# A change to a kernel

A Trainium2 kernel in Tile for eight cores. Each change is traced through the code before it is run; then its result is given, and at the end why.

## The inputs

From the reference program:

~~~python
kernel_name = 'mk_conv_seq_d1_conv_nchw512_1da565'
_drawn_inputs = setup_float32
def setup_float32(seed: int = 0):
    np.random.seed(seed)
    _w = jnp.asarray
    def _rec_inputs():
        import jax
        import jax.numpy as jnp
        _gk = jax.random.key(0)
        x = 7.22e-05 + 1 * jax.random.normal(jax.random.fold_in(_gk, 1), (16, 512, 32, 32), jnp.float32)
        return x
    x = _rec_inputs()
    def _L0_conv_setup():
        import jax, jax.numpy as jnp
        import numpy as np
        NUM_HEADS = 8
        NUM_GROUPS = 32
        EPS = 1e-05
        def group_norm(x, w, b):
            B, C, H, W = x.shape
            xg = x.reshape(B, NUM_GROUPS, -1)
            mean = xg.mean(axis=-1, keepdims=True)
            var = xg.var(axis=-1, keepdims=True)
            xg = (xg - mean) * jax.lax.rsqrt(var + EPS)
            return xg.reshape(B, C, H, W) * w[None, :, None, None] + b[None, :, None, None]
        key = jax.random.key(0)
        ks = jax.random.split(key, 3)
        B, C, H, W = (16, 512, 32, 32)
        x = jax.random.normal(ks[0], (B, C, H, W), dtype=jnp.float32)
        norm_w = jnp.ones((C,), jnp.float32)
        norm_b = jnp.zeros((C,), jnp.float32)
        qkv_w = jax.random.normal(ks[1], (3 * C, C), dtype=jnp.float32) * C ** (-0.5)
        qkv_b = jnp.zeros((3 * C,), jnp.float32)
        proj_w = jax.random.normal(ks[2], (C, C), dtype=jnp.float32) * C ** (-0.5)
        proj_b = jnp.zeros((C,), jnp.float32)
        return {'x': x, 'norm_w': norm_w, 'norm_b': norm_b, 'qkv_w': qkv_w, 'qkv_b': qkv_b, 'proj_w': proj_w, 'proj_b': proj_b}
    _L0_conv_all = _L0_conv_setup()
    _L0_conv_in = {k: v for k, v in _L0_conv_all.items() if k in ('norm_w', 'norm_b', 'qkv_w', 'qkv_b', 'proj_w', 'proj_b', )}
    del _L0_conv_all
    return {
        "x": x,
        "L0_conv_norm_w": _L0_conv_in["norm_w"],
        "L0_conv_norm_b": _L0_conv_in["norm_b"],
        "L0_conv_qkv_w": _L0_conv_in["qkv_w"],
        "L0_conv_qkv_b": _L0_conv_in["qkv_b"],
        "L0_conv_proj_w": _L0_conv_in["proj_w"],
        "L0_conv_proj_b": _L0_conv_in["proj_b"],
    }
def setup_float32(seed=0):
    import zlib
    import numpy as np
    out = dict(_drawn_inputs(seed))
    spreads = {'L0_conv_norm_w': (1.0, 0.2),
     'L0_conv_norm_b': (0.0, 0.1),
     'L0_conv_qkv_b': (0.0, 0.1),
     'L0_conv_proj_b': (0.0, 0.1)}
    factors = {}
    for name, (base, spread) in spreads.items():
        noise = np.random.default_rng([zlib.crc32(name.encode()), seed]).standard_normal(out[name].shape)
        drawn = base * np.exp(spread * noise) if base else spread * noise
        out[name] = jnp.asarray(drawn.astype(out[name].dtype))
    for name, factor in factors.items():
        out[name] = (out[name] * factor).astype(out[name].dtype)
    return out
def setup_inputs():
    return {k: jnp.asarray(v).astype(jnp.bfloat16) for k, v in setup_float32(0).items()}
~~~

## The kernel

This version passes the check below.

~~~python
import contextlib
import numpy as np
from concourse import bass, mybir
from concourse.libnrt import (
    PhysicalAddress,
    get_dma_mask_from_physical,
    logical_to_physical_core_id,
)
BF = mybir.dt.bfloat16
F32 = mybir.dt.float32
I32 = mybir.dt.int32
ALU = mybir.AluOpType
ACTF = mybir.ActivationFunctionType
ENG = mybir.EngineType
X = mybir.AxisListType.X
XY = mybir.AxisListType.XY
NB = 2
C = 512
L = 1024
NH = 8
SCALE = 0.125
EPS = 1e-5
QC = 256
SHIFT = 40.0
R_LO, R_HI = 1e-30, 1e30
def input_shard_spec():
    return {"x": (("core_a", "core_b", "hbm"), None, None, None)}
@contextlib.contextmanager
def _tile(t):
    yield t
def _route(arm):
    lg = arm.logical % 128
    rank = lg % 8
    dst = logical_to_physical_core_id(lg - rank, arm.node_id_4, trn_type="TRN2")
    return rank, PhysicalAddress.from_phys(dst), get_dma_mask_from_physical(arm.pa.phys, dst)
def kernel(tc, ins, outs):
    nc = tc.nc
    out = outs[0]
    chunks = [
        (0, 0, 512, 0, 4), (0, 512, 512, 0, 2), (0, 512, 512, 2, 4), (1, 0, 512, 0, 2),
        (1, 0, 512, 2, 4), (1, 512, 256, 0, 2), (1, 512, 256, 2, 4), (1, 768, 256, 0, 1),
        (1, 768, 256, 2, 3), (1, 768, 256, 1, 2), (1, 768, 256, 3, 4),
    ]
    nch = len(chunks)
    recv = [
        nc.dram_tensor(f"recv{j}", [8, o1 - o0, 128, n], BF)
        for j, (_, _, n, o0, o1) in enumerate(chunks * 2)
    ]
    near = range(nch - 7, nch)
    ident_np = np.eye(128, dtype=mybir.dt.np(BF))
    grp_np = np.kron(np.eye(8), np.full((16, 16), 1.0 / 16)).astype(np.float32)
    cst_np = np.concatenate([ident_np, grp_np.view(ident_np.dtype)], axis=1)
    cst_d = nc.inline_tensor(np.ascontiguousarray(cst_np), name="cst_tab")
    with (
        tc.tile_pool(name="const", bufs=1) as const,
        tc.tile_pool(name="pp", bufs=8) as ppool,
        tc.tile_pool(name="work", bufs=2) as work,
        tc.sbuf_pool(name="flags", bufs=1) as fpool,
        tc.tile_pool(name="ps_s", bufs=2, space=bass.MemoryType.PSUM) as ps_s,
        tc.tile_pool(name="ps_av", bufs=1, space=bass.MemoryType.PSUM) as ps_av,
        tc.tile_pool(name="ps_o", bufs=2, space=bass.MemoryType.PSUM) as ps_o,
        _tile(fpool.tile([128, 8, 16], F32, name="gath")) as gath,
        _tile([
            fpool.tile([128, 8, chunks[j][4] - chunks[j][3], chunks[j][2]], BF, name=f"near{j}")
            for j in near
        ]) as recv_near,
        tc.collective(
            replica_groups=[list(range(8))],
            shared_outs=[r[:] for r in recv] + [r[:] for r in recv_near] + [gath[:]],
            sems=nch + 2,
        ) as cc,
    ):
        xt = [const.tile([128, 4, L], BF, name=f"x{b}") for b in range(NB)]
        wq = const.tile([128, 12, C], BF, name="wq")
        wp = const.tile([128, 4, C], BF, name="wp")
        xv = ins["x"].rearrange("b (t p) h w -> b p t (h w)", p=128)
        wv = ins["L0_conv_qkv_w"].rearrange("(s t p) c -> p s t c", p=128, s=3)
        wq4 = wq[:].rearrange("p (s t) c -> p s t c", s=3)
        prow = const.tile([24, 128], BF, name="prow")
        cst = const.tile([128, 384], BF, name="cst")
        ident = cst[:, 0:128]
        grp = cst[:, 128:384].bitcast(F32)
        nc.sync.dma_start(out=xt[0][:, 0, :], in_=xv[0, :, 0, :])
        nc.scalar.dma_start(out=xt[0][:, 1, :], in_=xv[0, :, 1, :])
        nc.sync.dma_start(out=xt[0][:, 2, :], in_=xv[0, :, 2, :])
        nc.scalar.dma_start(out=xt[0][:, 3, :], in_=xv[0, :, 3, :])
        nc.sync.dma_start(out=cst[:], in_=cst_d[:])
        for nm, r0, nr in (
            ("L0_conv_norm_w", 12, 4),
            ("L0_conv_norm_b", 16, 4),
            ("L0_conv_qkv_b", 0, 12),
            ("L0_conv_proj_b", 20, 4),
        ):
            nc.gpsimd.dma_start(
                out=prow[r0 : r0 + nr, :], in_=ins[nm].rearrange("(r c) -> r c", c=128)
            )
        vbias = const.tile([128, C], BF, name="vbias")
        nc.gpsimd.dma_start(
            out=vbias[:], in_=ins["L0_conv_qkv_b"][2 * C : 3 * C].partition_broadcast(128)
        )
        nc.sync.dma_start(out=wq4[:, 0:2, 0, :], in_=wv[:, 0:2, 0, :])
        nc.sync.dma_start(out=wq4[:, 0:2, 1, :], in_=wv[:, 0:2, 1, :])
        nc.sync.dma_start(out=wq4[:, 0:2, 2, :], in_=wv[:, 0:2, 2, :])
        nc.sync.dma_start(out=wq4[:, 0:2, 3, :], in_=wv[:, 0:2, 3, :])
        nc.sync.dma_start(out=wq4[:, 2, :, :], in_=wv[:, 2, :, :])
        nc.sync.dma_start(out=xt[1][:], in_=xv[1])
        wpv = ins["L0_conv_proj_w"].rearrange("(i r) (t j s) -> t j r i s", r=32, j=4, s=32)
        for t in range(4):
            for j in range(4):
                nc.sync.dma_start(
                    out=wp[32 * j : 32 * j + 32, t, :].rearrange("r (i s) -> r i s", s=32),
                    in_=wpv[t, j],
                )
        warm = const.tile([128, 8], F32, name="warm")
        nc.vector.memset(warm[:], 0.0)
        nc.scalar.activation(warm[:], warm[:], ACTF.Exp)
        idle = const.tile([128, 512], BF, name="idle")
        nc.vector.memset(idle[:], 1.0)
        nhalf = const.tile([128, 4], F32, name="nhalf")
        nc.vector.memset(nhalf[:], -0.5)
        par = const.tile([128, 24], F32, name="par")
        wqT = const.tile([128, 4, 3 * C], BF, name="wqT")
        wpT = const.tile([128, 4, C], BF, name="wpT")
        hT = [const.tile([128, 4, L], BF, name=f"h{b}") for b in range(NB)]
        qT = [const.tile([128, 4, L], BF, name=f"q{b}") for b in range(NB)]
        kT = [const.tile([128, 4, L], BF, name=f"k{b}") for b in range(NB)]
        vt = [const.tile([128, 8, NH, 65], BF, name=f"v{b}") for b in range(NB)]
        on = [const.tile([128, 8, C], BF, name="on0")[:], wq[:, 0:8, :]]
        oT = hT
        rinv = [const.tile([128, 8, 4, 2], F32, name=f"rinv{b}") for b in range(NB)]
        touch = const.tile([128, 1], F32, name="touch")
        cnt = const.tile([128, NB], BF, name="cnt")
        ones = const.tile([128, 128], BF, name="ones")
        nc.gpsimd.memset(ones[:], 1.0)
        mine = const.tile([128, 16], F32, name="mine")
        pbias = par[:, 20:24]
        raw = [wp[:].rearrange("p t c -> p (t c)"), wq[:, 8:12, :].rearrange("p t c -> p (t c)")]
        used = [0, 0]
        stage = []
        for j, (b, _, nn, o0, o1) in enumerate(chunks):
            k, size = int(nn == 512), (o1 - o0) * nn
            if b == 0:
                stage.append(const.tile([128, o1 - o0, nn], BF, name=f"stage{j}"))
            else:
                flat = raw[k][:, used[k] : used[k] + size]
                stage.append(flat.rearrange("p (t n) -> p t n", t=o1 - o0))
                used[k] += size
        for b in range(NB):
            nc.gpsimd.memset(vt[b][:, :, :, 64:65], 1.0)
        def prep_params():
            ptb = first_ps[:, 1, :].bitcast(BF)
            nc.tensor.transpose(ptb[:, 0:24], prow[:], ident[0:24, 0:24])
            nc.vector.tensor_copy(par[:], ptb[:, 0:24])
        def w_transpose(src, dst, ots, eng, pt=None):
            if pt is None:
                pt = ps_o.tile([128, 512], F32, name="o")[:]
            ptb = pt.bitcast(BF).rearrange("p (t c o) -> p t c o", t=len(ots), c=4)
            for t, ot in enumerate(ots):
                for ct in range(4):
                    nc.tensor.transpose(
                        ptb[:, t, ct, :], src[:, ot, ct * 128 : ct * 128 + 128], ident
                    )
            for t, ot in enumerate(ots):
                o0 = ot * 128
                if eng == 0:
                    nc.vector.tensor_copy(dst[:, :, o0 : o0 + 128], ptb[:, t])
                else:
                    nc.scalar.copy(dst[:, :, o0 : o0 + 128], ptb[:, t])
        st = [const.tile([128, 4, 2, 6], F32, name=f"st{b}") for b in range(NB)]
        mv = [const.tile([128, 4, 2], F32, name=f"mv{b}") for b in range(NB)]
        sab = [const.tile([128, 2, 4], F32, name=f"sab{b}") for b in range(NB)]
        def gn_stats(b, t, between=None):
            for k in range(2):
                nc.vector.bn_stats(st[b][:, t, k, :], xt[b][:, t, k * 512 : k * 512 + 512])
            if between is not None:
                between()
            nc.vector.bn_aggr(mv[b][:, t, :], st[b][:, t])
            m, v = mv[b][:, t, 0:1], mv[b][:, t, 1:2]
            nc.vector.tensor_scalar(v, m, m, v, ALU.mult, ALU.add)
        def gn_stats_act(b, t):
            scr = work.tile([128, L], BF, name="scr")
            nc.scalar.activation(
                scr[:], xt[b][:, t, :], ACTF.Identity, scale=1.0 / L, accum_out=mv[b][:, t, 0:1]
            )
            nc.scalar.activation(
                scr[:], xt[b][:, t, :], ACTF.Square, scale=L**-0.5, accum_out=mv[b][:, t, 1:2]
            )
        def gn_scale(b, eng):
            pg = ps_o.tile([128, 512], F32, name="o") if b else first_ps[:, 0, :]
            nc.tensor.matmul(
                pg[:, 0:8], grp, mv[b][:].rearrange("p a b -> p (a b)"), start=True, stop=True
            )
            gm = work.tile([128, 4, 2], F32, name="gm")
            nc.vector.tensor_copy(gm[:], pg[:, 0:8].rearrange("p (a b) -> p a b", a=4))
            sq2 = work.tile([128, 4], F32, name="sq2")
            eng.tensor_tensor(sq2[:], gm[:, :, 0], gm[:, :, 0], ALU.mult)
            var = work.tile([128, 4], F32, name="var")
            if eng is nc.vector:
                eng.scalar_tensor_tensor(
                    var[:], gm[:, :, 1], EPS, sq2[:], ALU.add, ALU.subtract
                )
                w_transpose(wq, wqT, (1, 5), 1)
                prep_params()
            else:
                eng.tensor_tensor(var[:], gm[:, :, 1], sq2[:], ALU.subtract)
                eng.tensor_scalar(var[:], var[:], EPS, None, ALU.add)
            rs = work.tile([128, 4], F32, name="rs")
            nc.gpsimd.tensor_tensor(rs[:], var[:], nhalf[:], ALU.pow)
            sa, sb = sab[b][:, 0, :], sab[b][:, 1, :]
            mw = work.tile([128, 4], F32, name="mw")
            eng.tensor_tensor(mw[:], gm[:, :, 0], par[:, 12:16], ALU.mult)
            ma = work.tile([128, 4], F32, name="ma")
            eng.tensor_tensor(ma[:], rs[:], mw[:], ALU.mult)
            eng.tensor_tensor(sa, rs[:], par[:, 12:16], ALU.mult)
            eng.tensor_tensor(sb, par[:, 16:20], ma[:], ALU.subtract)
        def gn_stats_both(b, t):
            scr = work.tile([128, L], BF, name="scr")
            nc.vector.tensor_scalar(
                scr[:], xt[b][:, t, :], 1.0 / L, 0.0, ALU.mult, ALU.add,
                accum_out=mv[b][:, t, 0:1],
            )
            scr = work.tile([128, L], BF, name="scr")
            nc.scalar.activation(
                scr[:], xt[b][:, t, :], ACTF.Square, scale=L**-0.5, accum_out=mv[b][:, t, 1:2]
            )
        def gn_apply(b, t, eng, ls=slice(0, L)):
            sa, sb = sab[b][:, 0, t : t + 1], sab[b][:, 1, t : t + 1]
            if eng is nc.scalar:
                nc.scalar.activation(
                    hT[b][:, t, ls], xt[b][:, t, ls], ACTF.Identity, scale=sa, bias=sb
                )
            else:
                eng.tensor_scalar(hT[b][:, t, ls], xt[b][:, t, ls], sa, sb, ALU.mult, ALU.add)
        def qk_piece(b, ot, half, eng=0, sl=None):
            sl = sl or slice(half * 512, half * 512 + 512)
            nn = sl.stop - sl.start
            def mms(ps, ct, rr):
                return [(ps[:, 0:nn], wqT[rr, ct, ot * 128 : ot * 128 + 128], hT[b][rr, ct, sl])]
            def evict(ps, eng=eng):
                dst = (qT[b] if ot < 4 else kT[b])[:, ot % 4, sl]
                ps = ps[:, 0:nn]
                if eng == 0:
                    nc.vector.tensor_scalar(dst, ps, par[:, ot : ot + 1], None, ALU.add)
                else:
                    nc.scalar.activation(dst, ps, ACTF.Identity, bias=par[:, ot : ot + 1])
            return mms, evict
        def v_piece(b, lt):
            def mms(ps, ct, rr):
                return [(ps, hT[b][rr, ct, lt * 128 : lt * 128 + 128], wqT[rr, ct, 1024:1536])]
            def evict(ps, eng=0):
                nc.vector.tensor_tensor(
                    vt[b][:, lt, :, 0:64], ps.rearrange("p (h d) -> p h d", h=NH),
                    vbias[:].rearrange("p (h d) -> p h d", h=NH), ALU.add,
                )
            return mms, evict
        def proj_piece(j, ots):
            b, l0, n, o0, _ = chunks[j]
            def mms(ps, ct, rr):
                return [
                    (
                        ps[:, k * n : k * n + n], wpT[rr, ct, ot * 128 : ot * 128 + 128],
                        oT[b][rr, ct, l0 : l0 + n],
                    )
                    for k, ot in enumerate(ots)
                ]
            def evict(ps):
                for k, ot in enumerate(ots):
                    proj_evict(j, ot, ps[:, k * n : k * n + n])
            return mms, evict
        def proj_evict(j, ot, ps):
            b, l0, n, o0, _ = chunks[j]
            nc.vector.scalar_tensor_tensor(
                stage[j][:, ot - o0, :], ps, pbias[:, ot : ot + 1], xt[b][:, ot, l0 : l0 + n],
                ALU.add, ALU.add,
            )
        ALL = slice(0, 128)
        ROWS = (slice(0, 64), slice(64, 128))
        def whole(*pieces):
            banks = [ps_o.tile([128, 512], F32, name="o")[:] for _ in pieces]
            for ct in range(4):
                for ps, (mms, _) in zip(banks, pieces):
                    for k, (o, w, m) in enumerate(mms(ps, ct, ALL)):
                        nc.tensor.matmul(
                            o, w, m, start=ct == 0 and k == 0, stop=ct == 3, skip_group_check=True
                        )
            for ps, (_, evict) in zip(banks, pieces):
                evict(ps)
        half_last = [0, 0]
        half_done = []
        def slot(piece, some=4):
            new = old = []
            if piece is not None:
                ps = ps_o.tile([128, 512], F32, name="o")[:]
                new = [(ct, k, t) for ct in range(4) for k, t in enumerate(piece[0](ps, ct, ROWS[0]))]
            last = 0
            if half_done:
                (mms, evict), ops, ct0 = half_done.pop()
                last = min(4, ct0 + some)
                old = [
                    (ct, k, t) for ct in range(ct0, last) for k, t in enumerate(mms(ops, ct, ROWS[1]))
                ]
            for k in range(max(len(new), len(old))):
                if k < len(new):
                    ct, kk, t = new[k]
                    nc.tensor.matmul(
                        *t, start=ct == 0 and kk == 0, stop=False, skip_group_check=True
                    )
                if k < len(old):
                    ct, kk, t = old[k]
                    nc.tensor.matmul(*t, start=False, stop=ct == 3, skip_group_check=True)
            if piece is not None:
                nc.vector.tensor_copy(touch[:], ps[:, 0:1])
                half_done.append((piece, ps, 0))
            if last == 4:
                evict(ops)
            elif last:
                half_done.append(((mms, evict), ops, last))
        def pair_whole(pieces):
            ps = ps_s.tile([128, 2, 512], F32, name="s")
            for j, (mms, evict) in enumerate(pieces):
                for ct in range(4):
                    for k, (o, w, m) in enumerate(mms(ps[:, j, :], ct, ALL)):
                        nc.tensor.matmul(
                            o, w, m, start=ct == 0 and k == 0, stop=ct == 3, skip_group_check=True
                        )
            for j, (mms, evict) in enumerate(pieces):
                evict(ps[:, j, :], 0)
        def o_transpose(b, lts, cts=range(4), pool=None):
            nl, n = len(lts), len(cts)
            if pool is None:
                pt = ps_o.tile([128, 512], F32, name="o")[:]
            else:
                name = "s" if pool is ps_s else "av"
                pt = pool.tile([128, 2, 512], F32, name=name)[:, 0, :]
            ptb = pt.bitcast(BF)[:, 0 : n * nl * 128].rearrange("p (c l) -> p c l", c=n)
            for k, ct in enumerate(cts):
                for i, lt in enumerate(lts):
                    nc.tensor.transpose(
                        ptb[:, k, i * 128 : i * 128 + 128],
                        on[b][:, lt, ct * 128 : ct * 128 + 128], ident,
                    )
            nc.vector.tensor_copy(
                oT[b][:, cts[0] : cts[0] + n, lts[0] * 128 : lts[0] * 128 + nl * 128], ptb
            )
        order = [
            (0, pr, half * 512 + qc * 256, 256)
            for half in range(2) for pr in range(4) for qc in range(2)
        ]
        order += [(1, pr, qc * 256, 256) for pr in range(4) for qc in range(2)]
        order += [(1, pr, qc * 256, 256) for qc in range(2, 4) for pr in range(4)]
        units = []
        for b, pr, q0, nq in order:
            nk = 512 // nq
            units += [(b, pr, q0, nq, k0, nk) for k0 in range(0, 8, nk)]
        ends = {}
        for j, (b, l0, nn, _, _) in enumerate(chunks):
            ends[j] = 1 + max(
                i for i, u in enumerate(units) if u[0] == b and l0 <= u[2] < l0 + nn
            )
        ptiles = {}
        acc = {}
        pending = []
        def finish_units():
            while pending:
                pending.pop(0)()
        def s_unit(i):
            b, pr, q0, nq, kt0, nk = units[i]
            ps = ps_s.tile([128, 2, 512], F32, name="s")
            for kk in range(nk):
                k0 = (kt0 + kk) * 128
                for h in range(2):
                    r = slice(64 * h, 64 * h + 64)
                    nc.tensor.matmul(
                        ps[:, h, kk * nq : kk * nq + nq],
                        kT[b][r, pr, k0 : k0 + 128],
                        qT[b][r, pr, q0 : q0 + nq],
                        start=kk == 0, stop=kk == nk - 1, skip_group_check=True,
                    )
            pt = ppool.tile([128, 2, 512], BF, name="p")
            nc.scalar.activation(pt[:], ps[:], ACTF.Exp, scale=SCALE, bias=-SHIFT)
            ptiles[i] = pt
        def av_unit(i):
            b, pr, q0, nq, kt0, nk = units[i]
            nt = nq // 128
            if kt0 == 0:
                if i == n - 8 // nk:
                    acc[b, pr, q0] = ps_s.tile([128, 2, 512], F32, name="s")
                else:
                    acc[b, pr, q0] = ps_av.tile([128, 2, 512], F32, name="av")
            av = acc[b, pr, q0]
            pt = ptiles.pop(i)
            if i >= n - 16 // nk:
                av_whole(i, av, pt)
                return
            for kk in range(nk):
                kt = kt0 + kk
                for qt in range(nt):
                    for h in range(2):
                        reg = (qt * 2 + h) * 65
                        for r in range(2):
                            rr = slice(64 * r, 64 * r + 64)
                            nc.tensor.matmul(
                                av[:, r, reg : reg + 65],
                                pt[rr, h, kk * nq + qt * 128 : kk * nq + qt * 128 + 128],
                                vt[b][rr, kt, 2 * pr + h, :],
                                start=kt == 0 and qt == 0 and h == 0,
                                stop=kt == 7, skip_group_check=True,
                            )
            if kt0 + nk == 8:
                w = nt * 130
                ta = work.tile([128, 260], F32, name="ta")
                sm = work.tile([128, 2, 2, 65], F32, name="sm")
                nc.vector.tensor_copy(ta[:, 0:w], av[:, 0, 0:w])
                nc.vector.tensor_tensor(
                    sm[:].rearrange("p a b c -> p (a b c)")[:, 0:w], av[:, 1, 0:w], ta[:, 0:w],
                    ALU.add,
                )
                pending.append(lambda: normalise(b, pr, q0, nt, sm[:, 0:nt]))
        def av_whole(i, av, pt):
            b, pr, q0, nq, kt0, nk = units[i]
            nt = nq // 128
            for kk in range(nk):
                kt = kt0 + kk
                for qt in range(nt):
                    for h in range(2):
                        reg = (qt * 2 + h) * 65
                        nc.tensor.matmul(
                            av[:, 0, reg : reg + 65],
                            pt[:, h, kk * nq + qt * 128 : kk * nq + qt * 128 + 128],
                            vt[b][:, kt, 2 * pr + h, :],
                            start=kt == 0 and qt == 0 and h == 0,
                            stop=kt == 7, skip_group_check=True,
                        )
            if kt0 + nk == 8:
                sums = av[:, 0, 0 : nt * 130].rearrange("p (a b c) -> p a b c", a=nt, b=2)
                pending.append(lambda: normalise(b, pr, q0, nt, sums))
        def normalise(b, pr, q0, nt, sums):
            lt = q0 // 128
            ri = rinv[b][:, lt : lt + nt, pr, :]
            nc.vector.reciprocal(ri, sums[:, :, :, 64])
            rb = ri.unsqueeze(3).to_broadcast([128, nt, 2, 64])
            nc.vector.tensor_tensor(
                on[b][:, lt : lt + nt, pr * 128 : pr * 128 + 128].rearrange(
                    "p a (b c) -> p a b c", b=2
                ),
                sums[:, :, :, 0:64], rb, ALU.mult,
            )
        def count_safe(b):
            r = rinv[b][:].rearrange("p a b c -> p (a b c)")
            g = work.tile([128, 64], F32, name="g")
            nc.vector.tensor_scalar(g[:], r, R_LO, None, ALU.is_ge)
            nc.vector.scalar_tensor_tensor(
                g[:], r, R_HI, g[:], ALU.is_le, ALU.mult, accum_out=cnt[:, b : b + 1]
            )
        def sum_safe():
            ps = ps_s.tile([128, 2, 512], F32, name="s")[:, 0, :]
            for b in range(NB):
                nc.tensor.matmul(
                    ps[:, 0:1], ones[:], cnt[:, b : b + 1], start=b == 0, stop=b == NB - 1
                )
            nc.vector.tensor_copy(mine[:], ps[:, 0:1].to_broadcast([128, 16]))
        def guarded(b, lt, h):
            rr, pr = slice(64 * (h % 2), 64 * (h % 2) + 64), h // 2
            ps = ps_s.tile([128, 2, 512], F32, name="s")
            sv = ps[:].rearrange("p a b -> p (a b)")
            for half in range(2):
                nc.tensor.matmul(
                    ps[:, half, :], qT[b][rr, pr, lt * 128 : lt * 128 + 128],
                    kT[b][rr, pr, half * 512 : half * 512 + 512], start=True, stop=True,
                )
            m = work.tile([128, 1], F32, name="m")
            nc.vector.reduce_max(m[:], sv, axis=X)
            nc.vector.tensor_scalar(m[:], m[:], -SCALE, None, ALU.mult)
            p = ppool.tile([128, 2, 512], BF, name="p")
            pv = p[:].rearrange("p a b -> p (a b)")
            nc.scalar.activation(pv, sv, ACTF.Exp, scale=SCALE, bias=m[:])
            pt = ppool.tile([128, 2, 512], BF, name="p")
            for half in range(2):
                po = ps_o.tile([128, 512], F32, name="o")
                pob = po[:].bitcast(BF)[:, 0:512]
                for k in range(4):
                    k0 = half * 512 + k * 128
                    nc.tensor.transpose(pob[:, k * 128 : k * 128 + 128], pv[:, k0 : k0 + 128], ident)
                nc.vector.tensor_copy(pt[:, half, :], pob)
            av = ps_av.tile([128, 2, 512], F32, name="av")
            for k in range(8):
                nc.tensor.matmul(
                    av[:, 0, 0:65], pt[:, k // 4, k % 4 * 128 : k % 4 * 128 + 128],
                    vt[b][:, k, h, :], start=k == 0, stop=k == 7,
                )
            ri = work.tile([128, 1], F32, name="ri")
            nc.vector.reciprocal(ri[:], av[:, 0, 64:65])
            nc.vector.tensor_scalar(
                on[b][:, lt, h * 64 : h * 64 + 64], av[:, 0, 0:64], ri[:], None, ALU.mult
            )
        work_items = []
        def add(rel, due, cost, fn):
            work_items.append((rel, due, cost, fn))
        QKV, PROJ, LATE, OTHER = range(4)
        for pr in range(1, 4):
            use = 8 * pr
            early = 4 if pr == 1 else 6
            add(0, use - early, QKV, qk_piece(0, 4 + pr, 0))
            add(0, use - early, QKV, qk_piece(0, pr, 0))
            if pr == 1:
                add(0, use - early + 2, OTHER, lambda: whole(qk_piece(0, 5, 1)))
            else:
                add(0, use - early + 2, QKV, qk_piece(0, 4 + pr, 1))
        for pr in range(4):
            add(0, 26 + 8 * pr, QKV, qk_piece(0, pr, 1))
        for pr in range(4):
            use = 64 + 8 * pr
            add(20, use - 6, QKV, qk_piece(1, 4 + pr, 0))
            add(20, use - 6, QKV, qk_piece(1, pr, 0))
            add(20, use - 4, QKV, qk_piece(1, 4 + pr, 1))
            add(20, 90 + 4 * pr, QKV, qk_piece(1, pr, 1))
        for lt in range(8):
            add(20, 64 + lt // 4 * 2, QKV, v_piece(1, lt))
        for j, (b, l0, nn, o0, o1) in enumerate(chunks[:-4]):
            rel = ends[j] + 2
            due = (58, 80, 84, 112, 112, 124, 124)[j]
            lts = range(l0 // 128, (l0 + nn) // 128)
            if b == 0:
                parts = [(16, range(2)), (0, range(2, 4))]
            elif nn == 512:
                parts = [(16, range(2)), (8, range(2, 3)), (0, range(3, 4))]
            else:
                parts = [(4, range(3)), (0, range(3, 4))]
            for early, cts in parts if o0 == 0 else ():
                add(
                    rel - early, due - 8 - early, OTHER,
                    lambda b=b, lts=lts, cts=cts: o_transpose(b, lts, cts),
                )
            step = 512 // nn
            for ot in range(o0, o1, step):
                piece = proj_piece(j, range(ot, ot + step))
                if b == 0:
                    add(rel, due, PROJ, piece)
                elif nn == 512:
                    add(rel, due, LATE, piece)
                else:
                    add(rel, due, OTHER, lambda piece=piece: whole(piece))
        b_last, l_last, n_last, _, _ = chunks[-1]
        lts_last = range(l_last // 128, (l_last + n_last) // 128)
        add(122, 124, OTHER, lambda: o_transpose(b_last, lts_last, range(2)))
        work_items.sort(key=lambda e: e[1])
        n = len(units)
        LAG = 4
        def run(e):
            work_items.remove(e)
            if e[2] == OTHER:
                e[3]()
            else:
                slot(e[3])
                half_last[:] = e[2], e[1]
        XS = (4, 6)
        def attention():
            for i in range(0, n + LAG, 2):
                if i < n:
                    s_unit(i)
                    if i in XS:
                        two = [e for e in work_items if e[0] <= i + 2 - LAG and e[2] == QKV][:2]
                        for e in two:
                            work_items.remove(e)
                        pair_whole([e[3] for e in two])
                    if i == n - 2:
                        av_unit(n - 6)
                        av_unit(n - 5)
                        finish_units()
                    s_unit(i + 1)
                if i == 64 + LAG:
                    count_safe(0)
                if i == 0:
                    wt = ps_av.tile([128, 2, 512], F32, name="av")
                    w_transpose(wq, wqT, (10, 11), 0, wt[:, 0, :])
                if i == 0:
                    whole(qk_piece(0, 0, 0, 1, slice(256, 512)))
                    whole(qk_piece(0, 4, 1))
                for t in {0: (0, 1), 2: (2,)}.get(i, ()):
                    gn_stats_act(1, t)
                if i < LAG:
                    for lt in range(2 * i, 2 * i + 4):
                        whole(v_piece(0, lt))
                        if lt == 5:
                            gn_stats(1, 3)
                    continue
                if i >= n:
                    break
                if i == n - 2:
                    continue
                av_unit(i - LAG)
                av_unit(i + 1 - LAG)
                if i == LAG:
                    gn_scale(1, nc.gpsimd)
                    for t in range(4):
                        gn_apply(1, t, nc.gpsimd)
                ready = [e for e in work_items if e[0] <= i + 2 - LAG]
                if ready:
                    run(ready[0])
                elif half_done and (half_last[0] == LATE or i >= half_last[1] + 2):
                    slot(None, 2)
                finish_units()
                if 8 <= i < 16:
                    nc.vector.transpose(wpT[:, i // 2 - 4, :], wp[:, i // 2 - 4, :])
            finish_units()
            while work_items:
                run(work_items[0])
            if half_done:
                slot(None)
            last_chunk()
        last_acc = []
        def last_proj(cts):
            ls = slice(l_last, l_last + n_last)
            if not last_acc:
                for k in range(2):
                    ps = ps_o.tile([128, 512], F32, name="o")
                    last_acc.extend(ps[:, h * n_last : (h + 1) * n_last] for h in range(2))
            for ct in cts:
                for ot in (0, 2, 1, 3):
                    if ct < 4:
                        w, m = wpT[:, ct, ot * 128 : ot * 128 + 128], oT[b_last][:, ct, ls]
                    else:
                        w, m = ident, xt[b_last][:, ot, ls]
                    nc.tensor.matmul(
                        last_acc[ot], w, m, start=ct == 0 and ot % 2 == 0, stop=ct == 3,
                        skip_group_check=True,
                    )
        def last_chunk():
            av_unit(n - 4)
            av_unit(n - 3)
            last_proj((0,))
            o_transpose(b_last, lts_last, range(2, 3), ps_s)
            av_unit(n - 2)
            av_unit(n - 1)
            last_proj((1,))
            finish_units()
            count_safe(1)
            last_proj((2,))
            o_transpose(b_last, lts_last, range(3, 4), ps_av)
            last_proj((4,))
            sum_safe()
            last_proj((3,))
            for k, ot in enumerate((0, 2, 1, 3)):
                dst, bias = stage[nch - 4 + k][:, 0, :], pbias[:, ot : ot + 1]
                if ot < 2:
                    nc.vector.tensor_scalar(dst, last_acc[ot], bias, None, ALU.add)
                else:
                    nc.scalar.activation(dst, last_acc[ot], ACTF.Identity, bias=bias)
        with tc.manual_schedule(engines={ENG.PE, ENG.Activation, ENG.DVE}):
            wake = ps_av.tile([128, 2, 512], F32, name="av")
            for k in range(14):
                nc.tensor.matmul(wake[:, 0, :], idle[:, 0:128], idle[:], start=True, stop=True)
            gn_stats_act(0, 1)
            gn_stats(0, 0)
            gn_stats(0, 2, lambda: gn_stats_both(0, 3))
            w_transpose(wq, wqT, (0, 4), 1)
            first_ps = ps_s.tile([128, 2, 512], F32, name="s")
            gn_scale(0, nc.vector)
            w_transpose(wq, wqT, (2, 6), 1)
            for t in range(4):
                gn_apply(0, t, nc.vector, slice(0, 512))
            w_transpose(wq, wqT, (3, 7), 1, ps_s.tile([128, 2, 512], F32, name="s")[:, 0, :])
            whole(qk_piece(0, 4, 0, 1), qk_piece(0, 0, 0, 0, slice(0, 256)))
            wv = ps_av.tile([128, 2, 512], F32, name="av")
            w_transpose(wq, wqT, (8, 9), 0, wv[:, 0, :])
            for t in range(4):
                gn_apply(0, t, nc.vector, slice(512, L))
            attention()
        total = sum(
            bin(get_dma_mask_from_physical(
                logical_to_physical_core_id(r, 0, trn_type="TRN2"),
                logical_to_physical_core_id(0, 0, trn_type="TRN2"),
            )).count("1")
            for r in range(1, 8)
        )
        def dst_view(r0, r1, b, l0, n, o0, o1):
            o = out.rearrange("(r b) c h w -> b r c (h w)", b=2)
            v = o[b, r0:r1, o0 * 128 : o1 * 128, l0 : l0 + n]
            return v if r0 else v.rearrange("r (t p) n -> p (r t) n", p=128)
        def deliver(js, again=False):
            for arm in tc.SwitchCoreId([ENG.Pool, ENG.SP], n=256):
                rank, dst, mask = _route(arm)
                if rank == 0 and js[0] == 0 and not again:
                    cc.wait_entry_barrier(synchronizes=[r[:] for r in recv + recv_near])
                for j in js:
                    chunk = chunks[j]
                    jj = j + nch if again else j
                    if rank == 0:
                        for k in (j,) if j < nch - 4 else range(j, nch) if j == nch - 4 else ():
                            nc.sync.dma_start(out=dst_view(0, 1, *chunks[k]), in_=stage[k][:])
                        if jj in near:
                            src = recv_near[jj - near[0]]
                            cc.wait_inc(cc.sems[jj], total, acquire=[src[:]])
                            for t in range(chunk[4] - chunk[3]):
                                b, l0, n, o0, _ = chunk
                                nc.sync.dma_start(
                                    out=dst_view(1, 8, b, l0, n, o0 + t, o0 + t + 1).rearrange(
                                        "r p n -> p r n"
                                    ),
                                    in_=src[:, 1:8, t, :],
                                )
                            continue
                        if not again:
                            cc.wait_inc(cc.sems[jj], total, acquire=[recv[jj][:]])
                        elif j == 0:
                            cc.wait_inc(
                                cc.sems[nch], total * nch, acquire=[r[:] for r in recv[nch:]]
                            )
                        nc.sync.dma_start(
                            out=dst_view(1, 8, *chunk),
                            in_=recv[jj][1:8].rearrange("r t p n -> r (t p) n"),
                        )
                    else:
                        cc.remote_dma(
                            recv_near[jj - near[0]][:, rank] if jj in near
                            else recv[jj][rank].rearrange("t p n -> p t n"), stage[j][:],
                            remote_sem=cc.sems[min(jj, nch)], pid=dst.pnc, routing_id=dst.rid,
                            dma_engine_mask=mask,
                        )
        deliver(range(nch - 4))
        cc.remote_dma_broadcast_einops(
            gath[:], mine[:], remote_sem=cc.sems[nch + 1], repeat="R p f -> S p R f"
        )
        deliver(range(nch - 4, nch))
        cc.wait_inc(cc.sems[nch + 1], 16, acquire=[gath[:]])
        unsafe = const.tile([128, 8], F32, name="unsafe")
        nunsafe = const.tile([128, 1], F32, name="nunsafe")
        nunsafe_i = const.tile([128, 1], I32, name="nunsafe_i")
        nc.vector.tensor_scalar(unsafe[:], gath[:, :, 0], 128.0 * 64 * NB, None, ALU.not_equal)
        nc.vector.reduce_sum(nunsafe[:], unsafe[:], axis=X)
        nc.vector.tensor_copy(nunsafe_i[:], nunsafe[:])
        flag = nc.values_load(nunsafe_i[0:1, 0:1], min_val=0, max_val=8)
        with tc.If(flag > 0):
            for b in range(NB):
                for lt in range(8):
                    for h in range(NH):
                        guarded(b, lt, h)
                    o_transpose(b, (lt,))
            for j, (_, _, _, o0, o1) in enumerate(chunks):
                for ot in range(o0, o1):
                    whole(proj_piece(j, (ot,)))
            deliver(range(nch), True)
~~~

## The check

Each version is built for the chip and then run in the instruction-level simulator with its race detector on. The run must end, and the outputs must be finite and agree with the reference within bounds. A version can fail by a data race, a semaphore race, a deadlock, NaN or inf, wrong values, a read of memory that it has not written, or a refusal by the build. The simulator fills memory that was never written with NaN and refuses most reads of bytes that still belong to an earlier tile. Tile gives a tile its slot at its first write; tiles of one tag take their slots in the order in which the code first writes them, while other ready work may be reordered; a deadlock over slots is found when the kernel is built.

## Change 1, to the kernel above

~~~diff
--- before.py
+++ after.py
@@ -285,6 +285,18 @@
                         )
             for ps, (_, evict) in zip(banks, pieces):
                 evict(ps)
+        def part(held, piece, cts):
+            mms, evict = piece
+            if not held:
+                held.append(ps_o.tile([128, 512], F32, name="o")[:])
+            ps = held[0]
+            for ct in cts:
+                for k, (o, w, m) in enumerate(mms(ps, ct, ALL)):
+                    nc.tensor.matmul(
+                        o, w, m, start=ct == 0 and k == 0, stop=ct == 3, skip_group_check=True
+                    )
+            if cts[-1] == 3:
+                evict(ps)
         half_last = [0, 0]
         half_done = []
         def slot(piece, some=4):
@@ -493,6 +505,7 @@
             nc.vector.tensor_scalar(
                 on[b][:, lt, h * 64 : h * 64 + 64], av[:, 0, 0:64], ri[:], None, ALU.mult
             )
+        split = []
         work_items = []
         def add(rel, due, cost, fn):
             work_items.append((rel, due, cost, fn))
@@ -539,13 +552,18 @@
                 elif nn == 512:
                     add(rel, due, LATE, piece)
                 else:
-                    add(rel, due, OTHER, lambda piece=piece: whole(piece))
+                    split.append((piece, []))
+        (pa, ha), (pb, hb) = split
+        add(rel - 2, due - 10, OTHER, lambda: part(ha, pa, range(3)))
+        add(rel + 2, due, OTHER, lambda: (part(ha, pa, (3,)), part(hb, pb, range(2))))
+        add(rel + 4, due, OTHER, lambda: part(hb, pb, (2, 3)))
         b_last, l_last, n_last, _, _ = chunks[-1]
         lts_last = range(l_last // 128, (l_last + n_last) // 128)
         add(122, 124, OTHER, lambda: o_transpose(b_last, lts_last, range(2)))
         work_items.sort(key=lambda e: e[1])
         n = len(units)
         LAG = 4
+        TAIL = 98
         def run(e):
             work_items.remove(e)
             if e[2] == OTHER:
@@ -567,6 +585,9 @@
                         av_unit(n - 6)
                         av_unit(n - 5)
                         finish_units()
+                    if TAIL <= i < n - 2:
+                        av_unit(i - LAG)
+                        av_unit(i + 1 - LAG)
                     s_unit(i + 1)
                 if i == 64 + LAG:
                     count_safe(0)
@@ -588,17 +609,20 @@
                     break
                 if i == n - 2:
                     continue
-                av_unit(i - LAG)
-                av_unit(i + 1 - LAG)
+                if i < TAIL:
+                    av_unit(i - LAG)
+                    av_unit(i + 1 - LAG)
                 if i == LAG:
                     gn_scale(1, nc.gpsimd)
                     for t in range(4):
                         gn_apply(1, t, nc.gpsimd)
                 ready = [e for e in work_items if e[0] <= i + 2 - LAG]
+                if half_done and half_done[0][2]:
+                    slot(None)
                 if ready:
                     run(ready[0])
                 elif half_done and (half_last[0] == LATE or i >= half_last[1] + 2):
-                    slot(None, 2)
+                    slot(None, 3)
                 finish_units()
                 if 8 <= i < 16:
                     nc.vector.transpose(wpT[:, i // 2 - 4, :], wp[:, i // 2 - 4, :])
~~~

### Trace

1. Hunks in the diff's order.
- `part(held, piece, cts)`: a partial `whole`. It takes one `ps_o` tile (tag "o", bufs=2) and keeps it in `held` across calls, evicting at ct 3.
- `split = []`: a Python list.
- Chunks with nn of 256: the two `whole` items become three `part` items with new rel and due.
- `TAIL = 98`: a constant.
- `attention`, first block: for 98 <= i < n-2 the two `av_unit` calls move before `s_unit(i + 1)`. They touch `ps_av` and tag "p".
- `attention`, second block: the old calls run only for i < TAIL. An early `slot(None)` is added, and `slot(None, 2)` becomes `slot(None, 3)`.

2. Does `(pa, ha), (pb, hb) = split` unpack exactly two? Within `chunks[:-4]`, j=5 and j=6 alone have nn=256. With `step` = 2, `range(0, 2, 2)` and `range(2, 4, 2)` give one piece each. The lambdas capture single-assignment names, so late binding is harmless. `rel` is evaluated at `add` time and holds j=6's value.

3. Numbers. Every entry has nq=256, hence nk=2 and four units; n = 128. For j=5 and 6 the matching q0 is 512, units 96..111, so `ends` = 112, rel = 114 and due = 124. An item is ready when `e[0] <= i - 2`. The tail list is then:
- `o_transpose` cts 0-2: rel 110, due 112
- part A (pa, ct 0-2): rel 112, due 114
- `o_transpose` ct 3: rel 114, due 116
- part B (pa ct 3, pb ct 0-1): rel 116, due 124
- part C (pb ct 2-3): rel 118, due 124
- last `o_transpose`: rel 122, due 124

4. Can part A read `oT` before it is written? The sort is on due and stable, and rel rises in the same order, so whenever a later item is ready every earlier one is ready and ahead in the list. Part A reads ct 0-2 after the first transpose, part B reads ct 3 after the second. The transposes themselves need `on`: unit 107 is consumed at i=110 and normalised by that trip's `finish_units`, and the first transpose runs at i >= 112. Unit 111 is consumed at i=114; the ct 3 transpose runs at i >= 116. All bytes are written first.

5. Which trip runs which item? Of 62 work items, four go through `pair_whole` at i=4 and 6. Ready work seems to fill each trip from i=4 to 96: 47 items with rel <= 90, against 47 trips. At i=98 nothing is ready; the last slot piece is a QKV one with due about 102, so no flush fires. Then come i=100 the ct 3 transpose of the first half, and i=102 to 108 the four LATE pieces (rel 98, due 112). At i=110 nothing is ready and `half_last[0] == LATE`, so `slot(None, 3)` runs ct 0-2 of the second row half and pushes ct0=3.

6. At i=112 `half_done[0][2]` is 3, so `slot(None)` runs: `last = min(4, 3 + 4)` = 4, ct 3, evict. `half_done` is empty afterwards, and the first transpose follows. i=114 is part A, 116 the ct 3 transpose, 118 part B, 120 part C, 122 nothing, 124 the last transpose.

7. Does a held tile deadlock the two "o" slots? First writes in order: L3, L4, transpose (112), `ha` (114), transpose (116), `hb` (118), transpose (124), two `last_proj` tiles. L3 is evicted at 108, and L4 at 112 before the first transpose. `ha` needs L4's slot, which is free. The transpose at 116 needs that of the transpose at 112, whose DVE copy was issued at 112; `ha` is still held, but `half_done` holds nothing, so only one slot is pinned. `hb` is allocated inside part B after `part(ha, pa, (3,))` has issued its evict. Part C evicts `hb` at 120. The early `slot(None)` is exactly what prevents a third live tile.

8. Do the accumulation flags survive the split? For `pa`, `start` is true only for ct 0, k 0; k 1 covers other columns of the same bank and finds cleared bits, so it overwrites. The PSUM page says first_mm clears the whole 2 KiB bank on the written quadrants. Anything with `start` between parts A and B goes to another tile, hence another bank. `cts[-1]` is 2, 3, 1, 3 over the four calls, so each piece evicts exactly once.

9. Row-tile hazards: `slot` writes rows 0-63 and later rows 64-127 into one bank. The copy to `touch` reads the bank after the first half, and the second half must wait for that read. The 3+1 split stays within `ROWS[1]`. `part` uses `ALL`, in a bank whose previous user was evicted by DVE. `proj_evict` reads a single PSUM tensor, with `xt` in SBUF: legal.

10. Moved `av_unit`: at i=96 units 92 and 93, at i=98 units 94 and 95, at i=124 units 120 and 121, at i=126 units n-6 and n-5 = 122 and 123, and `last_chunk` takes 124..127. None is lost or repeated. `ptiles[i-4]` and `[i-3]` were made by earlier `s_unit` calls; the move lowers the number of live "p" tiles, which has 8 slots. The `ps_s` accumulator is reached only for unit 124, in `last_chunk`. `ps_av`, one slot: each group's `ta` and `sm` evictions are issued within `av_unit`, and group 120..123 is normalised by the `finish_units` at i=126 before the next "av" tile.

11. Does the changed flush delay a query projection? The q piece for pr=3 is finished by the slot at i=102; its first reader is unit 108. The partial path now completes sooner than before. `oT[1]` aliases `hT[1]`: the last `hT` reads of columns 512..1023 end by 102, and the transposes into 512..767 start at 112.

12. `stage[5]` and `stage[6]` lie in `wp`, whose last ordinary reads are the DVE transposes at i = 8..14. Delivery still reads whole stages after both evicts, and no semaphore count changes. The fallback calls `whole` and `guarded`, untouched, after every "o" tile has been evicted.

13. Weighing: the riskiest new access is `ha`, held over the ct 3 transpose with only two "o" slots. It is closed by `if half_done and half_done[0][2]: slot(None)`, which leaves `half_done` empty before part A. The residual doubt is the hand-counted trip order. A pass is forecast.

Verdict before the run: it passes the check (chance of passing: 90 in 100).

### Result

The version passed the check.

## Why change 1 passed

A near version deadlocked:

~~~text
concourse.bass_interp.DeadlockException: Deadlock detected!
Tile o_3872 (needed by I-3873, InstMatmult from kernel.py::350) is waiting for a slot of tag 'o' (without tag= or offset=, a tile's tag is its name) of pool 'ps_o' (bufs=2); all of that tag's slots are held by o_3646, o_3816.
If the tiles on a line above must be live at the same time, raise bufs= for their tag or give some of them another tag.
Core 0, ins I-3874, InstMatmult from kernel.py::350 deadlocked waiting for instruction I-3873, InstMatmult from kernel.py::350 to start in instruction I-3874
[cut]
~~~

From that version to this one:

~~~diff
--- before.py
+++ after.py
@@ -556,6 +556,6 @@
         (pa, ha), (pb, hb) = split
         add(rel - 2, due - 10, OTHER, lambda: part(ha, pa, range(3)))
-        add(rel + 2, due, OTHER, lambda: (part(ha, pa, (3,)), part(hb, pb, range(3))))
-        add(rel + 4, due, OTHER, lambda: part(hb, pb, (3,)))
+        add(rel + 2, due, OTHER, lambda: (part(ha, pa, (3,)), part(hb, pb, range(2))))
+        add(rel + 4, due, OTHER, lambda: part(hb, pb, (2, 3)))
         b_last, l_last, n_last, _, _ = chunks[-1]
         lts_last = range(l_last // 128, (l_last + n_last) // 128)
@@ -564,4 +564,5 @@
         n = len(units)
         LAG = 4
+        TAIL = 98
         def run(e):
             work_items.remove(e)
@@ -585,4 +586,7 @@
                         av_unit(n - 5)
                         finish_units()
+                    if TAIL <= i < n - 2:
+                        av_unit(i - LAG)
+                        av_unit(i + 1 - LAG)
                     s_unit(i + 1)
                 if i == 64 + LAG:
@@ -606,6 +610,7 @@
                 if i == n - 2:
                     continue
-                av_unit(i - LAG)
-                av_unit(i + 1 - LAG)
+                if i < TAIL:
+                    av_unit(i - LAG)
+                    av_unit(i + 1 - LAG)
                 if i == LAG:
                     gn_scale(1, nc.gpsimd)
@@ -613,8 +618,10 @@
                         gn_apply(1, t, nc.gpsimd)
                 ready = [e for e in work_items if e[0] <= i + 2 - LAG]
+                if half_done and half_done[0][2]:
+                    slot(None)
                 if ready:
                     run(ready[0])
                 elif half_done and (half_last[0] == LATE or i >= half_last[1] + 2):
-                    slot(None, 2)
+                    slot(None, 3)
                 finish_units()
                 if 8 <= i < 16:
~~~

The weak point is tag "o" of `ps_o`, with bufs=2, now that `part` holds `ha` from i=114 to 118, across the trip at 116. Near the end the order is: the last LATE piece at i=108, `slot(None, ...)` at 110, a transpose at 112, `ha` at 114, a transpose at 116.

In the near version `slot(None, 2)` at 110 stops at ct0=2, so that piece stays in `half_done` unevicted. From 112 to 120 `ready` is non-empty, and the only flush is the `elif`, so nothing finishes it before 116. The LATE piece and `ha` then hold both slots, and the transpose at 116 has none. The message fits: `o_3872` waits while "all of that tag's slots are held by o_3646, o_3816". Counted from the hunk headers, `kernel.py::350` is the `nc.tensor.transpose(` in `o_transpose`, so a transpose is what waits; by the trip order the two holders are the LATE piece and `ha`.

Here `if half_done and half_done[0][2]: slot(None)` runs before `run(ready[0])`. At 112 it finds ct0=3, issues ct 3 and the evict, and empties `half_done`. The change from 2 to 3 alone would still leave the tile held. The split of `hb` and the move of `av_unit` free no "o" slot before 116. The deciding rule, two slots per tag, comes from the code and the message.

On a chip. No chip run of this version is shown, and a pass in the simulator leaves that open.

The trace in hindsight. The forecast was right, for the right cause. Steps 5 to 7 decided it: recounting gives 62 items, 47 of them in trips 4 to 96, no ready item at 98, 110 and 122, and at most two live "o" tiles.

Step 10 is false in "each group's `ta` and `sm` evictions are issued within `av_unit`". Units from 120 (`n - 16 // nk`) go through `av_whole`, which makes neither; group 120..123 is read from PSUM by `normalise`. The step's next clause gives the line that covers it, `finish_units()` at i=126.

The pass settles the doubt left in step 13 about the hand-counted trip order, as far as slots go.

To carry over. When a change holds a PSUM tile across scheduled trips, list every other holder of that tag, half-finished work in side lists included, and check that enough are evicted before each next first write to leave it one of the bufs slots.
